# A change to a kernel

A Trainium2 kernel in raw Bass. Each change is traced through the code before it is run; then its result is given, and at the end why.

## The inputs

The reference program's inputs, by name, type and shape:

~~~text
L0_attn_x: float32 [8, 512, 512]
L0_attn_w_attn: float32 [512, 1536]
L0_attn_b_attn: float32 [1536]
L0_attn_w_proj: float32 [512, 512]
L0_attn_b_proj: float32 [512]
L0_ffn_w_fc: float32 [2048, 512]
L0_ffn_w_proj: float32 [512, 2048]
~~~

## The kernel

This version passes the check below. Parts that the changes do not touch are left out, as marked.

~~~python
import numpy as np
from contextlib import ExitStack
import concourse.bass as bass
from concourse import mybir
BATCHES, T, E, HEADS = 8, 512, 512, 16
HD = E // HEADS
F = 4 * E
PARTS = 128
TB = T // PARTS
EC = E // PARTS
FC = F // PARTS
VW = 2 * HD + 1
# ... lines 13 to 23 left out
QK_AT = {1: (0, 0), 2: (0, 1), 3: (1, 0), 4: (1, 1), 7: (2, 0), 8: (2, 1), 11: (3, 0), 12: (3, 1)}
# ... lines 25 to 32 left out
PIECE_ORDER = tuple(MAGNITUDE_AT.values())
PAIR_AT = {0: 4, 2: 5, 4: 6, 6: 7}
PAIR2_AT = {h: PAIRS + h - 4 for h in range(4, 4 + PAIRS)}
STEP_MAX = {9: 0, 10: 1, 11: 2, 12: 3, 13: 4, 14: 5}
LATE_MAX = (6,)
EARLY = len(STEP_MAX) + len(LATE_MAX)
MAX_AT = {0: 7, 2: 8, 3: 9, 5: 10, 7: 11, 8: 12, 9: 13, 11: 14, 12: 15}
SHIFT_AT = 15
X_AT = {8: 0, 10: 1, 12: 2, 15: 3}
X_NORM_AT = 6
CONSTS = 13
def general_plan(prev, here, nxt, setup):
    uses = []
    for u in range(FC):
        uses += [("shift", 0)] if here and u == SHIFT_AT else []
        uses += [("up", u)] if prev else []
        uses += [("xT", X_AT[u])] if nxt and u in X_AT else []
    if nxt and not here:
# ... lines 51 to 59 stand in the diff
    return {name: k for k, name in enumerate(uses)}
N_FIRST = len(general_plan(False, False, True, False))
N_SETUP = len(general_plan(False, True, True, True))
N_USUAL = len(general_plan(True, True, True, False))
N_NO_NEXT = len(general_plan(True, True, False, False))
AFTER_O = N_USUAL - 1 - general_plan(True, True, True, False)["oT", 3]
# ... lines 66 to 73 stand in the diff
        uses += [("next max", h) for h in (LATE_MAX if here else range(EARLY))]
    return {use: 3 * k for k, use in enumerate(uses)}
def score_base(j):
    return 0 if isinstance(j, int) and j < 0 else 6 * HEADS * j + 3 * EARLY
def general_base(j):
    if isinstance(j, int) and j <= 0:
        return 0 if j < 0 else N_FIRST
    if isinstance(j, int) and j == BATCHES:
        return N_FIRST + N_SETUP + N_USUAL * (BATCHES - 2) + N_NO_NEXT
    return N_USUAL * j + (N_FIRST + N_SETUP - N_USUAL)
def general_bank(j, k):
    at = general_base(j) if isinstance(j, int) else N_FIRST + N_SETUP
    return (at + k) % 3
assert N_USUAL % 3 == 0
def need(eng, semaphore, count):
    if not isinstance(count, int) or count > 0:
        eng.wait_ge(semaphore, count)
def build(nc, x, w_attn, b_attn, w_proj, b_proj, w_fc, w_down, rope, out):
    f32, f16, bf16 = mybir.dt.float32, mybir.dt.float16, mybir.dt.bfloat16
    ALU = mybir.AluOpType
    ACT = mybir.ActivationFunctionType
    AX = mybir.AxisListType
    HI, LO = 0, 1
    x_v = x.rearrange("(r p) e -> p r e", p=PARTS)
    out_v = out.rearrange("(r p) e -> r p e", p=PARTS)
    with ExitStack() as ctx:
        def sb(name, shape, dt):
            return ctx.enter_context(nc.sbuf_tensor(name, shape, dt))
        def sem(name):
            return ctx.enter_context(nc.semaphore(name))
        wa = sb("wa", [PARTS, 2, EC, 3 * E], f16)
        wp = sb("wp", [PARTS, 2, EC, E], f16)
        t1T = sb("t1T", [PARTS, EC, F], f16)
        t2T = sb("t2T", [PARTS, FC, E], f16)
        c_sum = sb("c_sum", [PARTS, E], f32)
        qk_bias = sb("qk_bias", [PARTS, 2 * EC], f32)
# ... lines 110 to 120 left out
        qk = sb("qk", [PARTS, 2, HEADS, T], f16)
        v_sb = sb("v_sb", [PARTS, TB, HEADS, VW], f16)
        qkn = sb("qkn", [PARTS, 2, 4, T], f16)
        hT = sb("hT", [PARTS, 2, FC, T], f16)
        xT = sb("xT", [PARTS, 2, EC, T], f16)
        x2T = sb("x2T", [PARTS, 2, EC, T], f16)
# ... lines 127 to 135 left out
        m_f = sb("m_f", [HEADS * TB, PARTS], f32)
        m_half = sb("m_half", [HEADS * TB, 2, PARTS], f16)
# ... lines 138 to 148 left out
        gs = sb("gs", [PARTS, 2 * EC], f32)
# ... lines 150 to 155 left out
        PIECES = EC
        len_piece = FC * E // PIECES
        stage = hT[:, :, :, :].rearrange("p a c t -> p (a c t)").bitcast(f32)
        wa_in = stage[:, 0:EC * 3 * E].rearrange("p (c n) -> p c n", c=EC)
        y_sb = stage[:, 0:2 * E].rearrange("p (r e) -> p r e", r=2)
        xres = stage[:, 2 * E:6 * E].rearrange("p (b e) -> p b e", b=TB)
        oT = hT[:, 1, 8:12, :].rearrange("p c t -> p (c t)").rearrange(
            "p (r a c t) -> p r a c t", r=2, a=2, c=EC)
# ... lines 164 to 172 left out
        x2T_junk = x2T[:, 0, :, :].rearrange("p c t -> p (c t)")
        score = [ctx.enter_context(nc.psum_tensor(f"score{i}", [PARTS, 512], f32)) for i in range(3)]
        gen = [ctx.enter_context(nc.psum_tensor(f"gen{i}", [PARTS, 512], f32)) for i in range(3)]
        pv = ctx.enter_context(nc.psum_tensor("pv", [PARTS, 512], f32))
        down = ctx.enter_context(nc.psum_tensor("down", [PARTS, 512], f32))
        SQ_STEPS = 3 * FC
        H_SUM, H_SQ = 264, 268
        x_in, xres_in = sem("x_in"), sem("xres_in")
        wv_in, wp_in, rope_in, rows_in = sem("wv_in"), sem("wp_in"), sem("rope_in"), sem("rows_in")
        wqk_in = [sem(f"wqk_in{c}") for c in range(EC)]
# ... lines 183 to 194 left out
        g_full, g_drained = sem("g_full"), sem("g_drained")
        s_full, s_drained = sem("s_full"), sem("s_drained")
# ... lines 197 to 231 left out
        def _(sp):
# ... lines 233 to 236 left out
            for c in range(EC):
# ... lines 238 to 252 left out
            sp.dma_start(qk[96:98, 1, :, :], t16[96:98, 0, :].unsqueeze(1).to_broadcast([2, HEADS, T])
                         ).then_inc(k_rows, 16)
            def iteration(j, prev, here, nxt, setup):
                G, g0 = general_plan(prev, here, nxt, setup), general_base(j)
                S, s0 = score_plan(here, nxt), score_base(j)
                if nxt and here:
                    row = TB * (j + 1) if isinstance(j, int) else sp.snap(TB * (j + 1))
                    need(sp, xn_ready, TB * (j + 1))
                    if not setup:
                        sp.wait_ge(g_full, g0 - AFTER_O)
# ... lines 263 to 270 left out
                if here:
                    sp.wait_ge(g_drained, g0 + G["shift", 0] + 1)
                    for half in (HI, LO):
# ... lines 274 to 277 left out
                def store(tb):
                    row = TB * (j - 1) + tb if isinstance(j, int) else sp.snap(TB * (j - 1) + tb)
# ... lines 280 to 282 left out
                def stack(g):
                    if here:
                        n = max(4 * g + 3, max(h for h, what in QK_AT.items() if what[0] == g) + 2)
                        sp.wait_ge(s_full, s0 + S["scores", n] + 3)
                    else:
                        sp.wait_ge(g_drained, g0 + G["qk", (g, 1)] + 1)
# ... lines 289 to 294 left out
                for g in range(4):
                    if g == 3 and here:
# ... lines 297 to 300 left out
                        row = TB * j if isinstance(j, int) else sp.snap(TB * j)
# ... lines 302 to 311 left out
        def _(pe):
            pe.wait_ge(consts, CONSTS)
            pe.wait_ge(ident_copy, 3)
            def bias_columns():
                pe.wait_ge(bias_step, 4)
                for i in range(2 * EC):
                    mm = nc.tensor.matmul(down[:, i:i + 1], b_r1[:, PARTS * i:PARTS * (i + 1)], ones32[0:1, 0:1],
                                          start=True, stop=True)
                mm.then_inc(bias_cols, 1)
# ... lines 321 to 326 left out
            def sign_turn(pair):
# ... lines 328 to 330 left out
                for k in range(2):
                    for c in range(EC):
                        at = E * k + PARTS * c
                        mm = nc.tensor.transpose(signs[:, at:at + PARTS], t16[:, k, PARTS * c:PARTS * (c + 1)],
                                                 ident16[:, :])
                mm.then_inc(sign_full, 1)
            def iteration(j, prev, here, nxt, setup):
                G, g0 = general_plan(prev, here, nxt, setup), general_base(j)
                S, s0 = score_plan(here, nxt), score_base(j)
                def claim(name, n):
                    k = G[name, n]
                    need(pe, g_drained, g0 + k - 2)
                    return gen[general_bank(j, k)]
                def drained(name, n):
                    pe.wait_ge(g_drained, g0 + G[name, n] + 1)
                def claim_score(use, i):
                    need(pe, s_drained, s0 + S[use] + i - 2)
                    return score[i]
                def turn(bank, block, n=EC):
# ... lines 350 to 358 stand in the diff
                    cols = slice(PARTS * u, PARTS * (u + 1))
                    products(bank, [(t1T[:, c, cols], x2T[:, half, c, :]) for c in range(EC) for half in (HI, LO)]
                             ).then_inc(g_full, 1)
                def hidden_sums(u):
                    drained("up", u)
                    for half in (HI, LO):
                        for tb in range(TB):
                            first, final = u == 0 and half == HI, u == FC - 1 and half == LO
                            mm = nc.tensor.matmul(pv[:, H_SUM + tb:H_SUM + tb + 1],
                                                  hT[:, half, u, PARTS * tb:PARTS * (tb + 1)], ones16[:, 0:1],
                                                  start=first and tb == 0, stop=final, skip_group_check=True)
                    if u == FC - 1:
                        mm.then_inc(hsum_full, 1)
                def square_sums():
                    pe.wait_ge(sq_step, SQ_STEPS * j if here else SQ_STEPS * (j - 1) + FC - 1)
                    for tb in range(TB):
                        mm = nc.tensor.matmul(pv[:, H_SQ + tb:H_SQ + tb + 1], acc[:, PARTS * tb:PARTS * (tb + 1)],
                                              ones32[:, 0:1], start=True, stop=True)
                    mm.then_inc(hsq_full, 1)
                def ffn_down(tb, part):
                    if part == 0:
                        need(pe, down_drained, TB * (j - 1) + tb)
                    for u in range(4 * part, 4 * part + 4):
                        for half in (HI, LO):
                            mm = nc.tensor.matmul(down[:, :], hT[:, half, u, PARTS * tb:PARTS * (tb + 1)], t2T[:, u, :],
# ... lines 384 to 394 stand in the diff
                            mm = nc.tensor.matmul(bank[:, at:at + n], qk[0:96, 0, u, PARTS * tb:PARTS * (tb + 1)],
# ... lines 396 to 402 stand in the diff
                                                qk[0:98, 0, h, t0:t1], start=start, stop=True, skip_group_check=True)
                    if h == 0:
                        pe.wait_ge(k_rows, 16)
                        pe.wait_ge(shift_rows, 32 * (j + 1))
                    bank = claim_score(("scores", h), 0)
                    nc.tensor.matmul(bank[:, :].rearrange("p (b t) -> p b t", b=TB), identb[:, :],
                                     mask_b[:, :].unsqueeze(1).to_broadcast([PARTS, TB, PARTS]),
                                     start=True, stop=False, skip_group_check=True)
                    for s in range(TB):
                        mm = part(bank, PARTS * s, s, PARTS * s, PARTS * (s + 1), False)
                    mm.then_inc(s_full, 1)
                    bank = claim_score(("scores", h), 1)
                    part(bank, 0, 0, PARTS, T, True)
                    part(bank, 384, 2, 3 * PARTS, T, False).then_inc(s_full, 1)
                    bank = claim_score(("scores", h), 2)
                    part(bank, 0, 1, 2 * PARTS, T, True).then_inc(s_full, 1)
                def weigh(h):
                    pe.wait_ge(s_drained, s0 + S["scores", h] + 3)
                    need(pe, pv_drained, HEADS * j + h)
                    if prev and here and h == SQUARES_AT:
                        square_sums()
                    for tb in range(TB):
                        for s in range(tb + 1):
                            for half in (HI, LO):
                                at = block_at(s, tb)
                                mm = nc.tensor.matmul(pv[:, VW * tb:VW * (tb + 1)],
                                                      probs[:, h % 2, half, at:at + PARTS], v_sb[:, s, h, :],
                                                      start=(s == 0 and half == HI), stop=(s == tb and half == LO))
                    mm.then_inc(pv_full, 1)
                def x_turn(tb):
                    pe.wait_ge(xn_ready, TB * (j + 1) + tb + 1)
                    bank = claim("xT", tb)
                    turn(bank, lambda c: xn[:, tb % 2, PARTS * c:PARTS * (c + 1)]).then_inc(g_full, 1)
                def values(tb):
                    if not here and tb == 0:
                        drained("xT", 3)
                    bank = claim("v", tb)
                    rows = slice(PARTS * tb, PARTS * (tb + 1))
                    cols = slice(2 * E, 3 * E)
# ... lines 442 to 458 stand in the diff
                    bank = claim("oT", tb)
                    turn(bank, lambda c: xo[:, tb, PARTS * c:PARTS * (c + 1)]).then_inc(g_full, 1)
                def project(tb):
                    if setup and tb == 0:
                        pe.wait_ge(w_ready, 3)
                    drained("oT", tb)
                    bank = claim("proj", tb)
                    products(bank, [(oT[:, tb % 2, a, c, :], wp[:, b, c, :]) for c in range(EC)
                                    for a, b in ((HI, HI), (HI, LO), (LO, HI))] + [(lift[:, :], p_bias[:, :])]
                             ).then_inc(g_full, 1)
                def x2_turn(tb):
                    pe.wait_ge(xn2_ready, TB * j + tb + 1)
                    bank = claim("x2T", tb)
                    turn(bank, lambda c: xn[:, tb % 2, PARTS * c:PARTS * (c + 1)]).then_inc(g_full, 1)
                for u in range(FC):
                    if here and u == SHIFT_AT:
                        pe.wait_ge(s_drained, s0 + S["max", HEADS - 1] + 3)
                        bank = claim("shift", 0)
                        nc.tensor.transpose(bank[:, 0:PARTS], mx[:, :], ident32[:, :]).then_inc(g_full, 1)
                    if prev:
                        if u == 0:
                            pe.wait_ge(g_drained, g0)
# ... lines 481 to 483 left out
                    if here and u in MAX_AT:
                        max_pass(MAX_AT[u])
# ... lines 486 to 489 left out
                if prev:
                    ffn_down(0, 0)
                    ffn_down(0, 1)
                    hidden_sums(FC - 2)
                    hidden_sums(FC - 1)
                if here:
                    scores(0)
                if prev:
                    ffn_down(0, 2)
                    ffn_down(0, 3)
                    if not here:
                        square_sums()
                if nxt and not here:
                    pe.wait_ge(w_low, 2)
                    for tb in range(TB):
# ... lines 505 to 524 stand in the diff
                        elif nxt:
                            values(0)
                        if setup and h == 2:
                            gamma_total(1)
# ... lines 529 to 534 stand in the diff
                    for u in range(EARLY):
                        max_pass(u, 1)
                        if u % 2 == 0:
# ... lines 538 to 544 stand in the diff
                    o_turn(2)
                    project(1)
                    o_turn(3)
                    project(2)
                    project(3)
                    if setup:
                        pe.wait_ge(sign_drained, 2 * PAIRS)
                        for u in range(FC):
                            mm = nc.tensor.matmul(down[:, :], ones16[:, :], t2T[:, u, :], start=(u == 0),
# ... lines 554 to 568 stand in the diff
            def high(out, in_, bias=None, scale=1.0):
                if bias is None:
                    return nc.scalar.activation(out, in_, ACT.Copy, scale=scale)
                return nc.scalar.activation(out, in_, ACT.Identity, bias=bias, scale=scale)
            def iteration(j, prev, here, nxt, setup):
                G, g0 = general_plan(prev, here, nxt, setup), general_base(j)
                S, s0 = score_plan(here, nxt), score_base(j)
                def filled(name, n):
                    k = G[name, n]
                    act.wait_ge(g_full, g0 + k + 1)
                    return gen[general_bank(j, k)]
                def blocks(bank, n=PARTS):
                    return bank[:, :].rearrange("p (c t) -> p c t", t=n)
                def hidden(u):
                    bank = filled("up", u)
                    nc.scalar.activation(hT[:, HI, u, :], bank[:, :], ACT.Gelu, scale=gam[:, 0:1])
# ... lines 585 to 595 left out
                def x_turned(tb):
                    high(xT[:, HI, :, PARTS * tb:PARTS * (tb + 1)], blocks(filled("xT", tb))).then_inc(xT_hi, 1)
                def values(tb):
                    bank = filled("v", tb)
                    if here and tb == 0:
                        act.wait_ge(pv_full, HEADS * (j + 1))
                    high(v_sb[:, tb, :, 0:HD], blocks(bank, HD)).then_inc(v_hi, 1)
                def queries_keys(g, which):
                    bank = filled("qk", (g, which))
                    if not here and (g, which) == (0, 0):
                        act.wait_ge(w_ready, 2)
                    if which == 0:
                        need(act, stacked[(g - 2) % 4], 192 * (j + 1 + (1 if g >= 2 else 0)))
                    high(qkn[:, g % 2, 1 + which, :], bank[:, :], bias=qk_bias[:, EC * which + g:EC * which + g + 1]
                         ).then_inc(qk_hi, 1)
                def exponents(h):
                    for i, n in enumerate(SCORE_W):
                        act.wait_ge(s_full, s0 + S["scores", h] + i + 1)
                        nc.scalar.activation(probs[:, h % 2, HI, 512 * i:512 * i + n], score[i][:, 0:n], ACT.Exp,
                                             scale=1.0 / S_UP)
                        nc.scalar.activation(score[i][:, 0:n], score[i][:, 0:n], ACT.Exp, scale=1.0 / S_UP
# ... lines 617 to 621 left out
                def o_turned(tb):
                    high(oT[:, tb % 2, HI, :, :], blocks(filled("oT", tb))).then_inc(oT_hi, 1)
                def copy_y(tb):
                    bank = filled("proj", tb)
# ... lines 626 to 639 left out
                def x2_turned(tb):
                    high(x2T[:, HI, :, PARTS * tb:PARTS * (tb + 1)], blocks(filled("x2T", tb))).then_inc(x2T_hi, 1)
# ... lines 642 to 649 left out
                def sign_turned(pair):
                    act.wait_ge(sign_full, pair + 1)
                    if pair < PAIRS:
                        at = 2 * PARTS * pair
                        dst = t1T[:, :, at:at + 2 * PARTS].rearrange("p c (k t) -> p k c t", k=2)
                        src = signs.rearrange("p (k c t) -> p k c t", k=2, c=EC)
# ... lines 656 to 662 left out
                for u in range(FC):
# ... lines 664 to 673 left out
                    if nxt and u in X_AT:
                        if X_AT[u] == 0:
                            if not here:
                                act.wait_ge(wv_in, 16)
                                high(wa[:, HI, :, 2 * E:3 * E], wa_in[:, :, 2 * E:3 * E], scale=W_UP
# ... lines 679 to 684 left out
                if nxt and not here:
                    for c in range(EC):
                        act.wait_ge(rot_done, c + 1)
                        high(wa[:, HI, c, 0:2 * E], rot1[:, c % 2, :], scale=W_UP).then_inc(wqk_hi, 1)
                        values(c)
                for h in range(HEADS):
                    if nxt and h in QK_AT:
                        queries_keys(*QK_AT[h])
                    if nxt and not here:
                        if h == 3:
                            act.wait_ge(wp_in, 16)
                            high(wp[:, HI, :, :], x1[:, :, :], scale=W_UP).then_inc(wp_hi, 1)
                        if h in MAGNITUDE_AT:
                            magnitudes(0, wfc_in, MAGNITUDE_AT[h])
                    if here and h + 1 < HEADS:
                        exponents(h + 1)
                    if setup and h == 0:
                        magnitudes(1, wdown_in, PIECES - 1)
                    if setup and h in PAIR2_AT:
                        sign_turned(PAIR2_AT[h])
                    if prev and h in FINISH_AT:
                        final(FINISH_AT[h])
                if nxt and not here:
                    for pair in range(PAIRS_BEFORE):
                        sign_turned(pair)
                if prev and not here:
                    final(3)
# ... lines 712 to 718 stand in the diff
                    if prev:
                        final(3)
                    o_turned(2)
                    copy_y(1)
                    residual(0)
                    o_turned(3)
                    copy_y(2)
                    residual(1)
                    copy_y(3)
# ... lines 728 to 741 stand in the diff
            run(act, iteration)
        @block.vector
        def _(dve):
            V = nc.vector
            def low(out, whole, hi):
                return V.tensor_tensor(out, whole, hi, ALU.subtract)
            dve.wait_ge(consts, CONSTS)
            V.tensor_copy(ident16[:, :], ident32[:, :]).then_inc(ident_copy, 1)
            V.tensor_copy(identb[:, :], ident32[:, :]).then_inc(ident_copy, 1)
            V.tensor_copy(mask_b[:, :], m_stage).then_inc(ident_copy, 1)
            def rotation(c):
                cos2 = rope_sb[:, 0:E].unsqueeze(1).to_broadcast([PARTS, 2, E])
                dve.wait_ge(wqk_in[c], 16)
                if c >= 2:
                    dve.wait_ge(w_low, 2 + c - 1)
                V.tensor_tensor(rot1[:, c % 2, :].rearrange("p (a e) -> p a e", a=2),
                                wa_in[:, c, 0:2 * E].rearrange("p (a e) -> p a e", a=2), cos2, ALU.mult
                                ).then_inc(rot_step, 1)
            def rotated_low(c):
                dve.wait_ge(wqk_hi, c + 1)
                V.scalar_tensor_tensor(out=wa[:, LO, c, 0:2 * E], in0=rot1[:, c % 2, :], scalar=W_UP,
                                       in1=wa[:, HI, c, 0:2 * E], op0=ALU.mult, op1=ALU.subtract).then_inc(w_low, 1)
            def value_weights():
                dve.wait_ge(wv_hi, 1)
                for c in range(EC):
                    last_op = V.scalar_tensor_tensor(out=wa[:, LO, c, 2 * E:3 * E], in0=wa_in[:, c, 2 * E:3 * E],
                                                     scalar=W_UP, in1=wa[:, HI, c, 2 * E:3 * E],
# ... lines 769 to 780 left out
            def biases():
                dve.wait_ge(bias_step, 3)
                dve.wait_ge(rot_cross, 2 * EC + 2)
                V.tensor_tensor(b_r1, b_r1, b_r2, ALU.add).then_inc(bias_step, 1)
            def bias_ready():
                dve.wait_ge(bias_cols, 1)
                V.tensor_scalar(qk_bias[:, :], down[:, 0:2 * EC], W_UP, None, ALU.mult).then_inc(w_ready, 1)
            def projection_weights():
                dve.wait_ge(wp_hi, 1)
                for c in range(EC):
                    last_op = V.scalar_tensor_tensor(out=wp[:, LO, c, :], in0=x1[:, c, :], scalar=W_UP,
                                                     in1=wp[:, HI, c, :], op0=ALU.mult, op1=ALU.subtract)
                last_op.then_inc(w_ready, 1)
            def iteration(j, prev, here, nxt, setup):
                G, g0 = general_plan(prev, here, nxt, setup), general_base(j)
                S, s0 = score_plan(here, nxt), score_base(j)
                def bank_of(name, n):
                    return gen[general_bank(j, G[name, n])]
# ... lines 799 to 804 left out
                def thresholds(m):
                    s0 = 1 + 5 * m
# ... lines 807 to 809 left out
                    dve.wait_ge(g_step, s0 + 1)
# ... lines 811 to 814 left out
                    V.tensor_tensor(g_sq[:, m:m + 1], gam[:, m:m + 1], gam[:, m:m + 1], ALU.mult).then_inc(g_step, 1)
                    dve.wait_ge(g_step, s0 + 4)
                    if m == 1:
                        V.reciprocal(g_sq[:, 0:1], g_sq[:, 1:2]).then_inc(g_step, 1)
                        dve.wait_ge(g_step, s0 + 5)
                        V.tensor_scalar(c_fin[:, :], g_sq[:, 0:1], EPS_LN, None, ALU.mult).then_inc(g_step, 1)
                        dve.wait_ge(g_step, s0 + 6)
                def ternary(pair):
                    for k in range(2):
                        m, u = divmod(2 * pair + k, FC)
                        dve.wait_ge(tern_half, 2 * pair + k + 1)
                        if pair and k == 0:
                            dve.wait_ge(sign_full, pair)
                        V.scalar_tensor_tensor(out=t16[:, k, :], in0=stage[:, E * u:E * (u + 1)],
                                               scalar=theta[:, m, 0:1], in1=below[:, k, :], op0=ALU.is_gt,
                                               op1=ALU.subtract).then_inc(tern_ready, 1)
# ... lines 831 to 848 stand in the diff
                    V.tensor_scalar(m_f[:, :], bank[0:HEADS * TB, 0:PARTS], -1.0 / ROW_UP, P_LIFT * S_UP / ROW_UP,
                                    ALU.mult, ALU.add).then_inc(m_neg, 1)
                    dve.wait_ge(m_neg, j + 1)
                    V.tensor_copy(m_half[:, HI, :], m_f[:, :]).then_inc(m_hi, 1)
                    dve.wait_ge(m_hi, j + 1)
                    low(m_half[:, LO, :], m_f[:, :], m_half[:, HI, :]).then_inc(g_drained, 1)
                def moments(ln, tb):
                    V.tensor_scalar(negm[:, ln, tb:tb + 1], bn[:, ln, tb, 1:2], bn[:, ln, tb, 4:5], -0.5,
                                    ALU.add, ALU.mult)
                    V.bn_aggr(mv[:, ln, tb, :], bn[:, ln, tb, :]).then_inc(mv_done[ln], 1)
                def terms(ln, tbs, *var_ops):
                    V.tensor_scalar(veps[:, ln, tbs], mv[:, ln, tbs, 1], *var_ops).then_inc(ln_terms[ln], 1)
                def x_moments(tb):
                    if tb == 0:
                        dve.wait_ge(x_in, 16 * (j + 2))
                    V.bn_stats(bn[:, LX, tb, :], xo[:, tb, :]).then_inc(bn_done[LX], 1)
                    dve.wait_ge(bn_done[LX], TB * (j + 1) + tb + 1)
                    moments(LX, tb)
                    if tb == TB - 1:
                        dve.wait_ge(mv_done[LX], TB * (j + 2))
                        terms(LX, slice(0, TB), EPS_LN, None, ALU.add)
# ... lines 870 to 876 left out
                def hidden_variance():
                    if here:
                        dve.wait_ge(pv_full, HEADS * j + SQUARES_AT + 1)
# ... lines 880 to 904 left out
                def x_low(tb):
                    dve.wait_ge(xT_hi, TB * (j + 1) + tb + 1)
                    cols = slice(PARTS * tb, PARTS * (tb + 1))
                    low(xT[:, LO, :, cols], blocks(bank_of("xT", tb)), xT[:, HI, :, cols]).then_inc(g_drained, 1)
                def v_low(tb):
                    dve.wait_ge(v_hi, TB * (j + 1) + tb + 1)
                    low(v_sb[:, tb, :, HD + 1:VW], blocks(bank_of("v", tb), HD), v_sb[:, tb, :, 0:HD]
                        ).then_inc(g_drained, 1)
                def qk_low(g, which):
                    dve.wait_ge(qk_hi, 8 * (j + 1) + 2 * g + which + 1)
                    V.scalar_tensor_tensor(out=qkn[:, g % 2, 3 * which, :], in0=bank_of("qk", (g, which))[:, :],
                                           scalar=qk_bias[:, EC * which + g:EC * which + g + 1],
                                           in1=qkn[:, g % 2, 1 + which, :], op0=ALU.add, op1=ALU.subtract
                                           ).then_inc(g_drained, 1)
                def probs_low(h):
                    for i, n in enumerate(SCORE_W):
                        dve.wait_ge(exp_full, 48 * j + 3 * h + i + 1)
                        at = 512 * i
                        low(probs[:, h % 2, LO, at:at + n], score[i][:, 0:n], probs[:, h % 2, HI, at:at + n]
                            ).then_inc(s_drained, 1)
                def head_output(h):
                    n = HEADS * j + h
# ... lines 927 to 929 left out
                    pairs = bass.AP(pv, 0, [[512, PARTS], [VW, TB], [1, HD], [HD + 1, 2]])
                    V.tensor_reduce(oA[:, :, :], pairs, AX.X, ALU.add).then_inc(pv_drained, 1)
# ... lines 932 to 938 left out
                def o_low(tb):
                    dve.wait_ge(oT_hi, TB * j + tb + 1)
                    low(oT[:, tb % 2, LO, :, :], blocks(bank_of("oT", tb)), oT[:, tb % 2, HI, :, :]
                        ).then_inc(g_drained, 1)
                def y_moments(tb):
                    n = TB * j + tb
                    dve.wait_ge(y_copied, n + 1)
                    V.bn_stats(bn[:, LP, tb, :], bank_of("proj", tb)[:, :]).then_inc(g_drained, 1)
                    dve.wait_ge(g_drained, g0 + G["proj", tb] + 1)
                    moments(LP, tb)
                    dve.wait_ge(mv_done[LP], n + 1)
                    terms(LP, slice(tb, tb + 1), EPS_LN / PROJ_K ** 2, None, ALU.add)
                def first_sum(tb):
# ... lines 952 to 960 left out
                    terms(L1, slice(tb, tb + 1), 1.0 + EPS_BIT, EPS_LN * EPS_BIT, ALU.mult, ALU.add)
                def x2_low(tb):
                    dve.wait_ge(x2T_hi, TB * j + tb + 1)
                    cols = slice(PARTS * tb, PARTS * (tb + 1))
                    low(x2T[:, LO, :, cols], blocks(bank_of("x2T", tb)), x2T[:, HI, :, cols]).then_inc(g_drained, 1)
                for u in range(FC):
                    if setup and u in PAIR_AT:
                        ternary(PAIR_AT[u])
                    if here and u in MAX_AT:
                        maxima(MAX_AT[u])
# ... lines 971 to 991 left out
                if nxt and not here:
                    value_weights()
                    for c in range(EC):
                        dve.wait_ge(rot_step, c + 1)
                        dve.wait_ge(rot_cross, 2 * c + 2)
                        V.tensor_tensor(rot1[:, c % 2, :], rot1[:, c % 2, :], rot2[:, c % 2, :], ALU.add
                                        ).then_inc(rot_done, 1)
                        if c >= 1:
                            rotated_low(c - 1)
                            if c + 1 < EC:
                                rotation(c + 1)
                            v_low(c - 1)
                    rotated_low(EC - 1)
                    biases()
                    v_low(TB - 1)
                    bias_ready()
# ... lines 1008 to 1015 stand in the diff
                        qk_low(*QK_AT[h])
                    if nxt and not here and h == 3:
                        projection_weights()
                    if prev and here and h == SQUARES_AT:
                        hidden_variance()
                        final_terms(0)
                    if here:
# ... lines 1023 to 1028 stand in the diff
                    if setup and h == 2:
                        thresholds(1)
                    if setup and h + 1 in PAIR2_AT:
                        ternary(PAIR2_AT[h + 1])
                if nxt and not here:
                    thresholds(0)
                    dve.wait_ge(k_rows, 16)
                    for u in range(EARLY):
                        if u % 2 == 0:
                            ternary(u // 2)
                        maxima(u, 1)
                if prev and not here:
                    final(3)
                    final_terms(3)
# ... lines 1043 to 1049 stand in the diff
                        final(3)
                        final_terms(3)
                    y_moments(0)
                    o_low(2)
                    y_moments(1)
                    o_low(3)
                    first_sum(0)
                    y_moments(2)
                    first_sum(1)
# ... lines 1059 to 1074 stand in the diff
            run(dve, iteration)
        @block.gpsimd
        def _(pool):
            P = nc.gpsimd
            n_const = [0]
            def const(op):
                op.then_inc(consts, 1)
                n_const[0] += 1
            const(P.memset(ident32[:, :], 0.0))
            const(P.memset(mask_rows[:, :], 0.0))
            const(P.memset(m_stage, 0.0))
            const(P.memset(ones16[:, :], 1.0))
            const(P.memset(ones32[:, :], 1.0))
            const(P.memset(lift[:, :], BIAS_UP))
            const(P.memset(mhalf[:, :], -0.5))
            const(P.memset(mx[:, :], 0.0))
# ... lines 1091 to 1108 left out
            def crossed_weights():
                pool.wait_ge(rope_in, 16)
                for c in range(EC):
# ... lines 1112 to 1117 left out
            def iteration(j, prev, here, nxt, setup):
                G, g0 = general_plan(prev, here, nxt, setup), general_base(j)
                S, s0 = score_plan(here, nxt), score_base(j)
# ... lines 1121 to 1128 left out
                def power1(ln, b, tb):
                    n = TB * b + tb + 1
                    power(ln, slice(tb, tb + 1), n, n)
                def squares(u):
# ... lines 1133 to 1139 left out
                    pool.wait_ge(g_drained, g0 + G["up", u] + 1)
# ... lines 1141 to 1144 left out
                    P.tensor_tensor(whole[:, :], hT[:, HI, u, :], hT[:, LO, u, :], ALU.add).then_inc(sq_step, 1)
# ... lines 1146 to 1162 left out
                for u in range(FC):
# ... lines 1164 to 1168 left out
                    if nxt and u == (5 if setup else 2):
                        power(LX, slice(0, TB), j + 2, j + 2)
# ... lines 1171 to 1191 left out
def rope_table():
    freqs = (np.float32(THETA) ** (-(np.arange(0, HD, 2, dtype=np.float32) / np.float32(HD)))).astype(np.float32)
    angle = np.outer(np.arange(HEADS, dtype=np.float32), freqs).astype(np.float32)
# ... lines 1195 to 1216 left out
~~~

## The check

Each version is built for the chip and then run in the instruction-level simulator with its race detector on. The run must end, and the outputs must be finite and agree with the reference within bounds. A version can fail by a data race, a semaphore race, a deadlock, NaN or inf, wrong values, a read of memory that it has not written, or a refusal by the build. The simulator fills memory that was never written with NaN and refuses most reads of bytes that still belong to an earlier tile.

## Change 1, to the kernel above

~~~diff
--- before.py
+++ after.py
@@ -51,9 +51,10 @@
         uses += [("v", tb) for tb in range(TB)]
     for h in range(HEADS):
         uses += [("qk", QK_AT[h])] if nxt and h in QK_AT else []
+        uses += [("next max", 3 * STEP_MAX[h] + i) for i in range(3)] if here and nxt and h in STEP_MAX else []
     if here:
-        for name, n in (("v", 0), ("v", 1), ("oT", 0), ("oT", 1), ("proj", 0), ("oT", 2), ("proj", 1),
-                        ("oT", 3), ("proj", 2), ("proj", 3), ("v", 2), ("x2T", 0), ("v", 3), ("x2T", 1),
+        for name, n in (("v", 0), ("oT", 0), ("oT", 1), ("proj", 0), ("oT", 2), ("proj", 1), ("oT", 3),
+                        ("proj", 2), ("proj", 3), ("v", 1), ("x2T", 0), ("v", 2), ("x2T", 1), ("v", 3),
                         ("x2T", 2), ("x2T", 3)):
             if name != "v" or nxt:
                 uses.append((name, n))
@@ -66,8 +67,6 @@
 def score_plan(here, nxt):
     uses = [("max", h) for h in range(EARLY, HEADS)] + [("scores", 0)] if here else []
     for h in range(HEADS):
-        if nxt and here and h in STEP_MAX:
-            uses.append(("next max", STEP_MAX[h]))
         if here and h + 1 < HEADS:
             uses.append(("scores", h + 1))
     if nxt:
@@ -350,9 +349,9 @@
                     for c in range(n):
                         mm = nc.tensor.transpose(bank[:, PARTS * c:PARTS * (c + 1)], block(c), ident32[:, :])
                     return mm
-                def products(bank, pairs, part=slice(None)):
-                    for n in range(len(pairs))[part]:
-                        mm = nc.tensor.matmul(bank[:, :], *pairs[n], start=(n == 0), stop=(n == len(pairs) - 1))
+                def products(bank, pairs):
+                    for n, (a, b) in enumerate(pairs):
+                        mm = nc.tensor.matmul(bank[:, :], a, b, start=(n == 0), stop=(n == len(pairs) - 1))
                     return mm
                 def up(u):
                     bank = claim("up", u)
@@ -384,11 +383,14 @@
                                                   start=(u == 0 and half == HI), stop=(u == FC - 1 and half == LO))
                     if part == 3:
                         mm.then_inc(down_full, 1)
-                def max_pass(u, ahead=0):
+                def max_pass(u, ahead=0, in_general=False):
                     if u % 4 == 0:
                         pe.wait_ge(stacked[u // 4], 192 * (j + ahead + 1))
                     for i, tbs in enumerate(((3,), (0, 2), (1,))):
-                        bank = claim_score(("next max" if ahead else "max", u), i)
+                        if in_general:
+                            bank = claim("next max", 3 * u + i)
+                        else:
+                            bank = claim_score(("next max" if ahead else "max", u), i)
                         at = 0
                         for tb in tbs:
                             n = PARTS * (tb + 1)
@@ -396,7 +398,7 @@
                                                   qk[0:96, 1, u, 0:n], start=(at == 0), stop=True,
                                                   skip_group_check=True)
                             at += n
-                        mm.then_inc(s_full, 1)
+                        mm.then_inc(g_full if in_general else s_full, 1)
                 def scores(h):
                     def part(bank, at, s, t0, t1, start):
                         return nc.tensor.matmul(bank[:, at:at + t1 - t0], qk[0:98, 1, h, PARTS * s:PARTS * (s + 1)],
@@ -442,17 +444,13 @@
                     products(bank, [(xT[:, a, c, rows], wa[:, b, c, cols]) for c in range(EC)
                                     for a, b in ((HI, HI), (HI, LO), (LO, HI))] + [(lift[:, :], v_bias[:, :])]
                              ).then_inc(g_full, 1)
-                def queries_keys(g, which, next_max=None):
+                def queries_keys(g, which):
                     if (g, which) == (0, 0) and here:
                         drained("xT", 3)
                     bank = claim("qk", (g, which))
                     cols = slice(E * which + PARTS * g, E * which + PARTS * (g + 1))
-                    pairs = [(wa[:, a, c, cols], xT[:, b, c, :]) for c in range(EC)
-                             for a, b in ((HI, HI), (HI, LO), (LO, HI))]
-                    products(bank, pairs, slice(0, len(pairs) // 2))
-                    if next_max is not None:
-                        max_pass(next_max, 1)
-                    products(bank, pairs, slice(len(pairs) // 2, None)).then_inc(g_full, 1)
+                    products(bank, [(wa[:, a, c, cols], xT[:, b, c, :]) for c in range(EC)
+                                    for a, b in ((HI, HI), (HI, LO), (LO, HI))]).then_inc(g_full, 1)
                 def o_turn(tb):
                     if tb == 0:
                         pe.wait_ge(o_ready, HEADS * (j + 1))
@@ -505,20 +503,16 @@
                         values(tb)
                     pe.wait_ge(w_low, 2 + EC)
                 for h in range(HEADS):
-                    next_max = STEP_MAX.get(h) if here and nxt else None
                     if nxt and h in QK_AT:
-                        queries_keys(*QK_AT[h], next_max)
+                        queries_keys(*QK_AT[h])
                         if not here and QK_AT[h] == (0, 0):
                             bias_columns()
                         if not here and QK_AT[h] == (3, 1):
                             gamma_total(0)
                     pieces = DOWN_AT.get(h, ()) if prev else ()
-                    if h and pieces:
-                        ffn_down(*pieces[0])
-                    if next_max is not None and h not in QK_AT:
-                        max_pass(next_max, 1)
-                    for tb, part in pieces[1:]:
-                        ffn_down(tb, part)
+                    if h:
+                        for tb, part in pieces:
+                            ffn_down(tb, part)
                     if here:
                         if h + 1 < HEADS:
                             scores(h + 1)
@@ -529,6 +523,8 @@
                         if setup and h in PAIR2_AT:
                             sign_turn(PAIR2_AT[h])
                         weigh(h)
+                        if nxt and h in STEP_MAX:
+                            max_pass(STEP_MAX[h], 1, in_general=True)
                     if h == 0 and pieces:
                         ffn_down(*pieces[0])
                 if nxt and not here:
@@ -538,7 +534,7 @@
                             sign_turn(u // 2)
                 if here:
                     if nxt:
-                        values(1)
+                        max_pass(LATE_MAX[0], 1)
                     o_turn(0)
                     o_turn(1)
                     project(0)
@@ -554,15 +550,15 @@
                                                   stop=(u == FC - 1))
                         mm.then_inc(c_full, 1)
                     if nxt:
-                        values(2)
+                        values(1)
                     x2_turn(0)
                     if nxt:
+                        values(2)
+                    x2_turn(1)
+                    if nxt:
                         values(3)
-                    x2_turn(1)
                     x2_turn(2)
                     x2_turn(3)
-                    if nxt:
-                        max_pass(LATE_MAX[0], 1)
             run(pe, iteration)
         @block.scalar
         def _(act):
@@ -712,7 +708,6 @@
                 if here:
                     if nxt:
                         values(0)
-                        values(1)
                     o_turned(0)
                     o_turned(1)
                     copy_y(0)
@@ -728,14 +723,16 @@
                     residual(2)
                     normalise2(0)
                     if nxt:
-                        values(2)
+                        values(1)
                     residual(3)
                     normalise2(1)
                     x2_turned(0)
                     if nxt:
-                        values(3)
+                        values(2)
                     normalise2(2)
                     x2_turned(1)
+                    if nxt:
+                        values(3)
                     normalise2(3)
                     x2_turned(2)
                     x2_turned(3)
@@ -831,18 +828,22 @@
                 def hidden_low(u):
                     dve.wait_ge(h_full, FC * (j - 1) + u + 1)
                     low(hT[:, LO, u, :], bank_of("up", u)[:, :], hT[:, HI, u, :]).then_inc(g_drained, 1)
-                def maxima(u, ahead=0):
-                    dve.wait_ge(s_full, s0 + S["next max" if ahead else "max", u] + 3)
+                def maxima(u, ahead=0, in_general=False):
+                    if in_general:
+                        dve.wait_ge(g_full, g0 + G["next max", 3 * u + 2] + 1)
+                    else:
+                        dve.wait_ge(s_full, s0 + S["next max" if ahead else "max", u] + 3)
                     V.tensor_copy(spare[:, :], mhalf[:, 0:1])
                     for i, tbs in enumerate(((3,), (0, 2), (1,))):
+                        bank = bank_of("next max", 3 * u + i) if in_general else score[i]
                         at = 0
                         for tb in tbs:
                             n = PARTS * (tb + 1)
-                            part = score[i][:, at:at + n]
+                            part = bank[:, at:at + n]
                             op = V.tensor_tensor_reduce(part, part, mask_rows[:, T - n:T], 1.0, -3.0e38, ALU.add,
                                                         ALU.max, mx[:, TB * u + tb:TB * u + tb + 1])
                             at += n
-                        op.then_inc(s_drained, 1)
+                        op.then_inc(g_drained if in_general else s_drained, 1)
                 def halve_maxima():
                     bank = bank_of("shift", 0)
                     dve.wait_ge(g_full, g0 + G["shift", 0] + 1)
@@ -1008,8 +1009,6 @@
                 for h in range(HEADS):
                     if setup and h == 2:
                         magnitude(1)
-                    if here and nxt and h in STEP_MAX:
-                        maxima(STEP_MAX[h], 1)
                     if nxt and h in QK_AT:
                         if not here and QK_AT[h] == (3, 1):
                             magnitude(0)
@@ -1023,6 +1022,8 @@
                         head_output(h)
                         if h + 1 < HEADS:
                             probs_low(h + 1)
+                        if nxt and h in STEP_MAX:
+                            maxima(STEP_MAX[h], 1, in_general=True)
                     if prev and h in FINAL_AT:
                         final(FINAL_AT[h])
                         final_terms(FINAL_AT[h])
@@ -1043,7 +1044,7 @@
                 if here:
                     if nxt:
                         v_low(0)
-                        v_low(1)
+                        maxima(LATE_MAX[0], 1)
                     o_low(0)
                     o_low(1)
                     if prev:
@@ -1059,16 +1060,16 @@
                     y_moments(3)
                     first_sum(2)
                     if nxt:
-                        v_low(2)
+                        v_low(1)
                     first_sum(3)
                     x2_low(0)
                     if nxt:
+                        v_low(2)
+                    x2_low(1)
+                    if nxt:
                         v_low(3)
-                    x2_low(1)
                     x2_low(2)
                     x2_low(3)
-                    if nxt:
-                        maxima(LATE_MAX[0], 1)
                 if setup:
                     dve.wait_ge(c_full, 1)
                     V.tensor_copy(c_sum[:, :], down[:, :]).then_inc(c_ready, 1)
~~~

### Trace

1. Hunks in order.
- general_plan: adds 18 ("next max", n) uses on the `gen` banks; v(1), v(2), v(3) move later.
- score_plan: drops the six ("next max", STEP_MAX) entries, on `score` banks, `s_full`, `s_drained`.
- PE products: the `part` slice goes.
- PE max_pass: `in_general` picks `gen` claims and `g_full`.
- PE queries_keys: one unsplit product chain.
- PE head loop: max_pass follows `weigh(h)`.
- PE tail: late max_pass moves before o_turn(0); values(1..3) move later.
- ACT: values(1..3) move the same way.
- DVE maxima: `gen` variant with `g_drained`.
- DVE head loop: maxima follows probs_low(h+1).
- DVE tail: late maxima after v_low(0), v_low(1..3) later.

2. General counts. The usual iteration has 1 shift, 16 up, 4 xT, 8 qk, 18 next max and 16 tail uses: 63, and `assert N_USUAL % 3 == 0` holds. N_FIRST is 4 + 4 + 8 = 16. N_SETUP is 1 + 4 + 8 + 18 + 16 = 47. The sum is 63, so general_base(1) = 63 and the symbolic form gives 63*j. `general_bank` uses 63 + k, which agrees modulo 3. N_NO_NEXT is 1 + 16 + 12 = 29, with no next max. The general side follows the new plan by itself.

3. Does the general order match the plan? At h = 11 the plan has qk(3,0), then next max 6, 7, 8. PE issues queries_keys(3,0), scores(12), weigh(11), then max_pass(2), claiming `3 * u + i` = 6, 7, 8. DVE runs qk_low, head_output(11), probs_low(12), maxima(2), with one `g_drained` increment per bank. First trip h = 9: n = 0, 1, 2; last h = 14: n = 15, 16, 17. Tail on PE: v0, oT0, oT1, proj0, oT2, proj1, oT3, proj2, proj3, v1, x2T0, v2, x2T1, v3, x2T2, x2T3, equal to the plan. The increments match.

4. Could the new general claims stall the setup iteration? `claim` needs g_drained >= g0 + k - 2, the use three back. Next max 3 at h = 10 needs next max 0 drained by DVE at h = 9, after probs_low(10). That needs the exponents of scores(10), which PE issued earlier at h = 9. No wait points forward.

5. Are the qk rows ready? max_pass(0) at h = 9 waits `stacked[0]` >= 192*(j+2), and max_pass(4) at h = 13 waits `stacked[1]`. SP's stack(0) needs scores n = max(3, 4) = 4 and stack(1) needs n = max(7, 6) = 7, both issued before. The late u = 6 needs no wait of its own, since PE already waited for `stacked[1]` at u = 4.

6. Operands of the `gen` maxima: tensor_tensor_reduce takes one PSUM input (`part`) and `mask_rows`, and writes fp32 PSUM, as it did on `score[i]`. The `gen` tensors have the same [PARTS, 512] f32 shape, and the widest pass takes 128 + 384 = 512 columns, one bank. The target `mx` columns 0..23 belong to the next batch; this batch's `mx` was read by the shift transpose at u = 15, whose completion DVE's shift handling waits on. Closed by `dve.wait_ge(g_full, g0 + G["shift", 0] + 1)`.

7. Does the delayed v_sb write stay safe? ACT's first `values` waits pv_full >= HEADS*(j+1), so every weigh of this batch is complete before any v_sb write. The next batch's weigh waits on `s_drained` from probs_low, which DVE reaches after v_low(3), and v_low(3) waits `v_hi`. Both halves are ordered.

8. Score counts. Before, the plan of a usual iteration: 9 max (7..15), scores 0, 6 next max, 15 scores, 1 late next max = 32 uses, 96 increments. `score_base` says `6 * HEADS * j + 3 * EARLY` = 96*j + 21, which agrees. After: 9 + 1 + 15 + 1 = 26 uses, 78 increments. Is `score_base` altered? The function stands directly after score_plan and no hunk touches it, so it still steps by 96.

9. Values by hand. Iteration -1: `for u in range(EARLY): max_pass(u, 1)` gives 7*3 = 21 on `s_full` and `s_drained`. Iteration 0 starts at s0 = 21, consistent. Its 26 score uses bring both to 21 + 78 = 99; the 18 passes at h = 9..14 now increment `g_full` and `g_drained` through `g_full if in_general else s_full` and its DVE partner. SP's waits within iteration 0 use s0 = 21 and are met.

10. Iteration 1: s0 = 96 + 21 = 117. At u = 0 `MAX_AT[0]` = 7. PE's max_pass(7) has 7 % 4 = 3, so no stacked wait, then claim_score(("max", 7), 0) with S = 0 needs s_drained >= 117 + 0 - 2 = 115. The value is 99. DVE's maxima(7) waits s_full >= 117 + 0 + 3 = 120, with 99 present. Could anything else raise them? Every printed increment comes from max_pass, scores, maxima and probs_low, all counted. PE is the only producer of s_full and is itself stopped; DVE, in order behind its wait, cannot raise s_drained. Neither moves again.

11. The shortfall would be 18 per iteration, so the later ones are no better. The stale base is too high, so no engine runs early on it, and no race arises from it in iteration 0, where s0 = 21 is consistent.

12. The remaining tail: late max_pass(6) claims score uses 75..77 of the plan and needs scores(15) drained, which probs_low(15) does at h = 14. DVE does v_low(0) first; ACT's values(0) waits pv_full 16, from weigh(15), which PE issues before the late pass. This place holds.

13. Weighing: general-bank accounting, row readiness and tail order close. The certain fault is the unaltered 96-per-batch base against 78 increments. The forecast is that the run stops at the start of iteration 1, PE waiting for 115 and DVE for 120 with both counters at 99.

Verdict before the run: it deadlocks (chance of passing: 3 in 100).

### Result

The version deadlocked.

~~~text
DeadlockException: Deadlock detected!
simulate(): machine quiescent with 65 timeline(s) still parked — deadlock:
  core 0 I-10567: parked on SemWait { wait: SyncWait { sync_type: semaphore, id: 149, ant_name: Some("g_drained"), wait_mode: sem_ge_imm, wait_value: Some(64), wait_reg: None }, receive_overhead_ns: 35 }
  core 0 I-1794: parked on SemWait { wait: SyncWait { sync_type: semaphore, id: 151, ant_name: Some("s_drained"), wait_mode: sem_ge_imm, wait_value: Some(115), wait_reg: None }, receive_overhead_ns: 29 }
[cut]
~~~

## Trying a fix

Step 10 found the fault, on the counts of steps 8 and 9: `s_drained` with `wait_value: Some(115)` is the first claim of `max_pass(7)` in iteration 1. The repair is a batch stride equal to the 78 increments of the new plan. The message is cut before any `s_full` wait of 120 shows.

~~~diff
--- before.py
+++ after.py
@@ -74,5 +74,5 @@
     return {use: 3 * k for k, use in enumerate(uses)}
 def score_base(j):
-    return 0 if isinstance(j, int) and j < 0 else 6 * HEADS * j + 3 * EARLY
+    return 0 if isinstance(j, int) and j < 0 else 3 * len(score_plan(True, True)) * j + 3 * EARLY
 def general_base(j):
     if isinstance(j, int) and j <= 0:
~~~

The plan with a next batch has 26 distinct uses, so the stride becomes 78 and iteration 1 starts at 99; its first claim then asks for 97 and `maxima(7)` for 102, which `max_pass(7)` supplies. A symbolic j still gets an integer factor. The last batch only reads a base. The risk is a second fault in the reordered tail, hidden until now, or a left-out wait with a fixed count; the printed waits of the tail and of `stack` hold. Chance of passing: 90 in 100.

The patched version passed the check.

The run confirms the stride of 78: with this one line changed the check passes, so no second fault was hidden behind the first within the check's reach. The patched version was not run on a chip. The patch cures the fault, adds no order beyond the plan and gives up no part of the change. Changing the constant in `score_base` to 78 by hand would do too, but would go stale at the next change of the plan.

## Why change 1 failed

The rule is arithmetic in the code: the base of a batch must be the sum of all increments that the earlier batches make on the stream. `general_base` takes its steps from the lengths of its plans and followed the change; `score_base` writes its step as a constant. Before the change a batch with a next one had 2 * HEADS = 32 score uses of three increments each, so `6 * HEADS` happened to equal the plan.

On a chip the same semaphore waits could never be met, so the kernel would hang; the Trainium skill's page on debugging hangs lists unsatisfiable semaphore waits as a cause (not run).

The trace in hindsight. The cause was reached; steps 8, 9 and 10 decide the case and hold. The patched version changes only `score_base` and passes, which settles the doubts of steps 2 to 7 and 12 on general order, claims, row readiness, `mx`, `v_sb` and the late pass, as far as the check reaches. Step 6 rested in part on DVE's shift handling, whose call is not printed; DVE's value of 120 in step 10 is not visible in the cut message. The parked `g_drained` wait for 64 is 63 + 1, likely a wait for the drain of `up` 0, which DVE would do after `maxima(7)`: a consequence.

To carry over. When a change moves, adds or removes uses of a counted semaphore stream, recompute the per-iteration increments of every stream it touches and compare them with each base formula, especially one written as a closed constant such as `6 * HEADS * j` instead of being derived from the plan's length.
